# A change to a kernel

A Trainium2 kernel in raw Bass for eight cores. Each change is traced through the code before it is run; then its result is given, and at the end why.

## The inputs

From the reference program:

~~~python
kernel_name = 'mk_sandwich_d1_jaxref_1024_65b3a4'
def setup_inputs(seed: int = 0):
    np.random.seed(seed)
    _w = jnp.asarray
    def _L0_attn_setup():
        import jax, jax.numpy as jnp
        import numpy as np
        B, L, D = (32, 2048, 1024)
        key = jax.random.key(seed)
        ks = jax.random.split(key, 6)
        x = jax.random.normal(ks[0], (B, L, D), dtype=jnp.float32)
        lam0 = jax.random.uniform(ks[1], (D,), minval=0.7, maxval=0.9, dtype=jnp.float32)
        lambda_log = jnp.log(lam0)
        gamma = jnp.ones((D,), dtype=jnp.float32)
        scale = 1.0 / np.sqrt(D)
        W_in = jax.random.normal(ks[2], (D, D), dtype=jnp.float32) * scale
        b_in = jnp.zeros((D,), dtype=jnp.float32)
        W_out = jax.random.normal(ks[3], (D, D), dtype=jnp.float32) * scale
        b_out = jnp.zeros((D,), dtype=jnp.float32)
        return {'x': x, 'lambda_log': lambda_log, 'gamma': gamma, 'W_in': W_in, 'b_in': b_in, 'W_out': W_out, 'b_out': b_out}
    _L0_attn_in = _L0_attn_setup()
    def _L0_ffn_setup():
        import jax, jax.numpy as jnp
        import numpy as np
        EMBED_DIM = 1024
        HIDDEN = 4 * EMBED_DIM
        BATCH, SEQ = (4, 4096)
        EPS = 1e-05
        def _quant_weight(w):
            s = jnp.clip(jnp.mean(jnp.abs(w)), EPS, None)
            wq = jnp.clip(jnp.round(w / s), -1.0, 1.0) * s
            return w + jax.lax.stop_gradient(wq - w)
        def _quant_act(x):
            scale = 127.0 / jnp.clip(jnp.max(jnp.abs(x), axis=-1, keepdims=True), EPS, None)
            xq = jnp.clip(jnp.round(x * scale), -128.0, 127.0) / scale
            return x + jax.lax.stop_gradient(xq - x)
        def _bitlinear(x, w):
            return jnp.einsum('bsi,oi->bso', _quant_act(x), _quant_weight(w))
        key = jax.random.key(seed)
        k1, k2, k3 = jax.random.split(key, 3)
        x = jax.random.normal(k1, (BATCH, SEQ, EMBED_DIM), dtype=jnp.float32)
        w1 = jax.random.normal(k2, (HIDDEN, EMBED_DIM), dtype=jnp.float32) * (1.0 / np.sqrt(EMBED_DIM))
        w2 = jax.random.normal(k3, (EMBED_DIM, HIDDEN), dtype=jnp.float32) * (1.0 / np.sqrt(HIDDEN))
        return {'x': x, 'w1': w1, 'w2': w2}
    _L0_ffn_in = _L0_ffn_setup()
    _d = {
        "L0_attn_x": _L0_attn_in["x"],
        "L0_attn_lambda_log": _L0_attn_in["lambda_log"],
        "L0_attn_gamma": _L0_attn_in["gamma"],
        "L0_attn_W_in": _L0_attn_in["W_in"],
        "L0_attn_b_in": _L0_attn_in["b_in"],
        "L0_attn_W_out": _L0_attn_in["W_out"],
        "L0_attn_b_out": _L0_attn_in["b_out"],
        "L0_ffn_w1": _L0_ffn_in["w1"],
        "L0_ffn_w2": _L0_ffn_in["w2"],
    }
    _x0 = _d["L0_attn_x"]
    _d["L0_attn_x"] = jax.random.normal(jax.random.fold_in(jax.random.key(seed), 1), (32, 2048, 1024), dtype=_x0.dtype)
    del _x0
    return _d
~~~

## The kernel

This version passes the check below. Parts that the changes do not touch are left out, as marked.

~~~python
import contextlib
import numpy as np
import concourse.bass as bass
import concourse.mybir as mybir
from concourse.bass_utils import run_bass_kernel_spmd
F32 = mybir.dt.float32
F32R = mybir.dt.float32r
BF16 = mybir.dt.bfloat16
F16 = mybir.dt.float16
FP8 = mybir.dt.float8e4
ALU = mybir.AluOpType
AF = mybir.ActivationFunctionType
AX = mybir.AxisListType
NCORES = 8
EPS = 1e-5
MAGIC = 1536.0
def build_program(NB=4, L=2048, D=1024, H=4096):
    R = NB * L
    NT = R // 128
    TA = 512
    NBLK = R // TA
    TPB = TA // 128
    SEGB = L // TA
    DT = D // 128
    HT = H // 128
    NCH = D * H // (128 * 1024)
    nc = bass.Bass("TRN2", target_bir_lowering=False)
    x_d = nc.dram_tensor("x", [R, D], F32, kind="ExternalInput").ap()
    win_d = nc.dram_tensor("winT", [128, DT * D], F32, kind="ExternalInput").ap()
    wout_d = nc.dram_tensor("woutT", [128, DT * D], F32, kind="ExternalInput").ap()
    vec_d = nc.dram_tensor("vecs", [128, 3 * DT], F32, kind="ExternalInput").ap()
    bout_d = nc.dram_tensor("b_out", [128, D], F32, kind="ExternalInput").ap()
    w1_d = nc.dram_tensor("w1T", [128, DT * H], F32, kind="ExternalInput").ap()
    w2_d = nc.dram_tensor("w2T", [128, HT * D], F32, kind="ExternalInput").ap()
    id_d = nc.dram_tensor("ident", [128, 128], F32, kind="ExternalInput").ap()
    y_d = nc.dram_tensor("y", [R, D], F32, kind="ExternalOutput").ap()
    ao_d = nc.dram_tensor("aoscr", [R, D], F32, kind="Internal").ap()
    ABS2, TERN1, TERN2 = (16, 44), (18, 44), (44, 63)
    def spread(c, span):
        return span[0] + (c * (span[1] - span[0])) // NCH
    def abs_chunks(t):
        return [c for c in range(2 * NCH)
                if (c // 2 if c < NCH else spread(c - NCH, ABS2)) == t]
    def tern_chunks(t):
        return [q for q in range(2 * NCH)
                if spread(q % NCH, TERN1 if q < NCH else TERN2) == t]
    NS1, NS2 = 8, 3
    loads = []
    for t in range(TERN2[0]):
        loads += [("abs", a) for a in abs_chunks(t)]
        loads += [("tern", q) for q in tern_chunks(t)]
    load_no = {what: n for n, what in enumerate(loads)}
    SUMB = (4, 11)
    es = contextlib.ExitStack()
    with es:
        def sb(name, shape, dt, stack=es):
            return stack.enter_context(nc.sbuf_tensor(name, shape, dt))
        def ps(name, shape, stack):
            return stack.enter_context(nc.psum_tensor(name, shape, F32))
        def S(name):
            return es.enter_context(nc.semaphore(name))
# ... lines 62 to 107 left out
        with contextlib.ExitStack() as st:
            wi_stg = sb("wi_stg", [128, DT * D], F32, st)
            stg = [sb(f"stg{i}", [128, 1024], F32, st) for i in range(NS1)]
        w1q = sb("w1q", [128, DT * H], FP8)
        w2q = sb("w2q", [128, HT * D], FP8)
        with contextlib.ExitStack() as pa:
            xr = [sb(f"xr{i}", [128, D], F32, pa) for i in range(4)]
            wst = [sb(f"wst{i}", [128, 1024], F32, pa) for i in range(3)]
            lnT = sb("lnT", [128, DT * TA], F32R, pa)
# ... lines 117 to 119 left out
            gu = [sb(f"gu{i}", [128, TA], F32, pa) for i in range(2)]
            ao = [sb(f"ao{i}", [128, D], F32, pa) for i in range(2)]
            pst = [ps(f"pst{i}", [128, 512], pa) for i in range(2)]
            psu = [ps(f"psu{i}", [128, TA], pa) for i in range(2)]
            psa = [ps(f"psa{i}", [128, D], pa) for i in range(2)]
        xb = [None, None]
        ab = [None, None]
        lb = [None, None]
        r2 = [None] * 6
        xb[0] = sb("xb0", [128, D], F32)
        ab[0] = sb("ab0", [128, D], F32)
        lb[0] = sb("lb0", [128, D], F32)
        cb = sb("cb", [128, D], F32)
        y16 = sb("y16", [128, H], F16)
        r2[5] = sb("r2_5", [128, D], F32)
        xb[1] = sb("xb1", [128, D], F32)
        ab[1] = sb("ab1", [128, D], F32)
        lb[1] = sb("lb1", [128, D], F32)
        for i in range(5):
            r2[i] = sb(f"r2_{i}", [128, D], F32)
        qdT = [sb(f"qdT{i}", [128, D], BF16) for i in range(2)]
        qd = [sb(f"qd{i}", [128, D], BF16) for i in range(2)]
        q16 = sb("q16", [128, D], F16)
        pad1 = sb("pad1", [128, 1536], F32)
        hb = sb("hb", [128, H], F32)
        qh = sb("qh", [128, H], BF16)
        qhT = [sb(f"qhT{i}", [128, H], BF16) for i in range(2)]
        t4 = [sb(f"t4_{i}", [128, D], F32) for i in range(2)]
        psh = [ps(f"psh{i}", [128, 1024], es) for i in range(3)]
        psf = ps("psf", [128, D], es)
        lnT3 = lnT[:].rearrange("p (k t) -> p k t", k=DT)
        yT3 = yT[:].rearrange("p (k t) -> p k t", k=DT)
        winT4 = winT[:].rearrange("p (k j m) -> p k j m", k=DT, j=DT)
        woutT3 = woutT[:].rearrange("p (k d) -> p k d", k=DT)
        w1q3 = w1q[:].rearrange("p (j h) -> p j h", j=DT)
        w2q3 = w2q[:].rearrange("p (i d) -> p i d", i=HT)
        qdT3 = [q[:].rearrange("p (j t) -> p j t", j=DT) for q in qdT]
        qhT3 = [q[:].rearrange("p (i t) -> p i t", i=HT) for q in qhT]
        vec_ld = S("vec_ld")
        id_ld = S("id_ld")
        bout_ld = S("bout_ld")
        wi_ld = [S(f"wi_ld{k}") for k in range(DT)]
        wo_ld = [S(f"wo_ld{k}") for k in range(DT)]
        x_ld = [S(f"x_ld{i}") for i in range(4)]
        stg_ld = [S(f"stg_ld{i}") for i in range(NS1)]
        wst_ld = [S(f"wst_ld{i}") for i in range(NS2)]
        ao_st = [S(f"ao_st{i}") for i in range(2)]
        xb_ld = [S(f"xb_ld{i}") for i in range(2)]
        ab_ld = [S(f"ab_ld{i}") for i in range(2)]
        qdT_ld = [S(f"qdT_ld{i}") for i in range(2)]
        qhT_ld = [[S(f"qhT_ld{i}{h}") for h in range(2)] for i in range(2)]
        y_st = [S(f"y_st{i}") for i in range(2)]
        s_cst = S("s_cst")
        s_lam = S("s_lam")
        s_gb = S("s_gb")
# ... lines 175 to 184 left out
        s_gu = S("s_gu")
        s_y = S("s_y")
        s_a = S("s_a")
        s_ao = S("s_ao")
        s_abs = S("s_abs")
        s_red = S("s_red")
# ... lines 191 to 221 left out
        blk = es.enter_context(nc.Block())
        def rows(t):
            return slice(128 * t, 128 * (t + 1))
        @blk.gpsimd
        def _(g):
            pm = 0
            g.memset(ones[:], 1.0)
            g.memset(magic[:], MAGIC)
            g.memset(zerov[:], 0.0)
            g.memset(mxh[:], EPS)
            g.memset(mhalf[:], -0.5).then_inc(s_cst)
            for t in range(4):
                g.dma_start(xr[t][:], x_d[rows(t), :]).then_inc(x_ld[t], 16)
            g.wait_ge(s_cst, 1)
            def stats1(t):
                nonlocal pm
                g.wait_ge(s_st1, t + 1)
                i = t % 4
                g.tensor_scalar(ve1[:, i:i + 1], mv1[:, 2 * i + 1:2 * i + 2], EPS, None,
                                op0=ALU.add).then_inc(s_pm)
                pm += 1
                g.wait_ge(s_pm, pm)
                g.tensor_tensor(rstd1[:, t:t + 1], ve1[:, i:i + 1], mhalf[:],
                                op=ALU.pow).then_inc(s_pm)
                pm += 1
                g.wait_ge(s_pm, pm)
                g.tensor_scalar(nb1[:, t:t + 1], mv1[:, 2 * i:2 * i + 1],
                                rstd1[:, t:t + 1], -1.0, op0=ALU.mult,
                                op1=ALU.mult).then_inc(s_rs1)
            def load_x(t):
                g.wait_ge(s_tp, 2 * (t - 3))
                g.dma_start(xr[t % 4][:], x_d[rows(t), :]).then_inc(x_ld[t % 4], 16)
            def store_ao(t):
                g.wait_ge(s_ao, t + 1)
                g.dma_start(ao_d[rows(t), :], ao[t % 2][:]).then_inc(ao_st[t % 2], 16)
            for t in range(TPB):
                stats1(t)
            for t in range(TPB):
                load_x(TPB + t)
            stats1(TPB)
            stats1(TPB + 1)
            for b in range(NBLK - 1):
                n1 = TPB * (b + 1)
                n2 = TPB * (b + 2)
                stats1(n1 + 2)
                stats1(n1 + 3)
                if b + 2 < NBLK:
                    load_x(n2)
                    load_x(n2 + 1)
                    load_x(n2 + 2)
                store_ao(TPB * b)
                if b + 2 < NBLK:
                    load_x(n2 + 3)
                store_ao(TPB * b + 1)
                if b + 2 < NBLK:
                    stats1(n2)
                store_ao(TPB * b + 2)
                if b + 2 < NBLK:
                    stats1(n2 + 1)
                store_ao(TPB * b + 3)
            def stats2(t):
                nonlocal pm
                i = t % 2
                g.wait_ge(s_st2, t + 1)
                g.tensor_scalar(ve2[:, i:i + 1], mv2[:, 2 * i + 1:2 * i + 2], EPS, None,
                                op0=ALU.add).then_inc(s_pm)
                pm += 1
                g.wait_ge(s_pm, pm)
                if t >= 2:
                    g.wait_ge(s_t2, t - 1)
                g.tensor_tensor(rstd2[:, i:i + 1], ve2[:, i:i + 1], mhalf[:],
                                op=ALU.pow).then_inc(s_pm)
                pm += 1
                g.wait_ge(s_pm, pm)
                g.tensor_scalar(nb2[:, i:i + 1], mv2[:, 2 * i:2 * i + 1],
                                rstd2[:, i:i + 1], -1.0, op0=ALU.mult,
                                op1=ALU.mult).then_inc(s_rs2)
            def stats3(t):
                nonlocal pm
                i = t % 2
                g.wait_ge(s_st3, t + 1)
                g.tensor_scalar(ve3[:, i:i + 1], mv3[:, 2 * i + 1:2 * i + 2], EPS, None,
                                op0=ALU.add).then_inc(s_pm)
                pm += 1
                g.wait_ge(s_pm, pm)
                if t >= 2:
                    g.wait_ge(s_m3, 4 * (t - 1))
                g.tensor_tensor(rstd3[:, i:i + 1], ve3[:, i:i + 1], mhalf[:], op=ALU.pow)
                if t >= 2:
                    g.wait_ge(s_c, t - 1)
                g.tensor_scalar(nm3[:, i:i + 1], mv3[:, 2 * i:2 * i + 1], -1.0, None,
                                op0=ALU.mult).then_inc(s_rs3)
# ... lines 314 to 338 left out
            def load_xa(t):
                if t >= 2:
                    g.wait_ge(s_r2, t - 1)
                elif t == 0:
                    g.wait_ge(s_tp, 2 * NT)
                else:
                    g.wait_ge(s_u, DT * NBLK)
                g.wait_ge(ao_st[t % 2], 16 * (t // 2 + 1))
                g.dma_start(xb[t % 2][:], x_d[rows(t), :]).then_inc(xb_ld[t % 2], 16)
                g.dma_start(ab[t % 2][:], ao_d[rows(t), :]).then_inc(ab_ld[t % 2], 16)
            def store_y(t):
                g.wait_ge(s_out, t + 1)
                g.dma_start(y_d[rows(t), :], t4[t % 2][:]).then_inc(y_st[t % 2], 16)
            load_xa(0)
            stats2(0)
            load_xa(1)
            store_ao(NT - 4)
            stats3(0)
            store_ao(NT - 3)
            load_xa(2)
            stats2(1)
            store_ao(NT - 2)
            stats3(1)
            store_ao(NT - 1)
            for s in range(NT + 3):
                if s + 3 < NT:
                    load_xa(s + 3)
                if 0 <= s - 3:
                    statsf(s - 3)
                    store_y(s - 3)
                if s + 2 < NT:
                    stats2(s + 2)
                    stats3(s + 2)
            g.wait_ge(y_st[0], 16 * (NT // 2))
            g.wait_ge(y_st[1], 16 * (NT // 2))
        @blk.sync
        def _(s):
            for k in range(DT):
                s.dma_start(wi_stg[:, 1024 * k:1024 * (k + 1)],
                            win_d[:, 1024 * k:1024 * (k + 1)]).then_inc(wi_ld[k], 16)
            for k in range(DT):
                s.dma_start(stg[k][:], wout_d[:, 1024 * k:1024 * (k + 1)]
                            ).then_inc(wo_ld[k], 16)
            for n, (what, c) in enumerate(loads):
                if n < NS1:
                    s.wait_ge(s_woc, n + 1)
                elif loads[n - NS1][0] == "abs":
                    s.wait_ge(s_abs, loads[n - NS1][1] + 1)
                else:
                    s.wait_ge(s_tern, loads[n - NS1][1] + 1)
                src = w1_d if c < NCH else w2_d
                cc = c % NCH
                s.dma_start(stg[n % NS1][:], src[:, 1024 * cc:1024 * (cc + 1)]
                            ).then_inc(stg_ld[n % NS1], 16)
            for c in range(NCH):
                if c >= NS2:
                    s.wait_ge(s_tern, NCH + c - NS2 + 1)
                s.dma_start(wst[c % NS2][:], w2_d[:, 1024 * c:1024 * (c + 1)]
                            ).then_inc(wst_ld[c % NS2], 16)
            def transpose_qd(t):
                s.wait_ge(s_qd, t + 1)
                if t >= 2:
                    s.wait_ge(s_h, 4 * (t - 1))
                s.dma_start_transpose(qdT3[t % 2], qd[t % 2][:]
                                      ).then_inc(qdT_ld[t % 2], 16)
            def transpose_qh(t):
                for hf in range(2):
                    s.wait_ge(s_qh, 2 * t + hf + 1)
                    if t >= 2:
                        s.wait_ge(s_f, t - 1)
                    s.dma_start_transpose(
                        qhT3[t % 2][:, 16 * hf:16 * (hf + 1), :],
                        qh[:, 2048 * hf:2048 * (hf + 1)]
                    ).then_inc(qhT_ld[t % 2][hf], 16)
            transpose_qd(0)
            for sl in range(NT + 1):
                if sl >= 1:
                    transpose_qh(sl - 1)
                if sl + 1 < NT:
                    transpose_qd(sl + 1)
        @blk.tensor
        def _(t):
            def transposes(ta):
                t.wait_ge(s_ln1, ta + 1)
                for hf in range(2):
                    grp = 2 * ta + hf
                    if grp >= 2:
                        t.wait_ge(s_lte, grp - 1)
                    mm = None
                    for r in range(4):
                        k = 4 * hf + r
                        mm = t.transpose(pst[hf][:, 128 * r:128 * (r + 1)],
                                         xr[ta % 4][:, 128 * k:128 * (k + 1)], ident[:])
                    mm.then_inc(s_tp)
            def w_out(b, tt):
                ta = TPB * b + tt
                if ta >= 2:
                    t.wait_ge(s_ao, ta - 1)
                mm = None
                for k in range(DT):
                    for hf in range(2):
                        mm = t.matmul(psa[ta % 2][:, 512 * hf:512 * (hf + 1)],
                                      yT3[:, k, 128 * tt:128 * (tt + 1)],
                                      woutT3[:, k, 512 * hf:512 * (hf + 1)],
                                      start=(k == 0), stop=(k == DT - 1))
                mm.then_inc(s_a)
            t.wait_ge(id_ld, 16)
            for tt in range(TPB):
                transposes(tt)
            for b in range(NBLK):
                t.wait_ge(s_lte, 2 * TPB * (b + 1))
                for k in range(DT):
# ... lines 451 to 455 left out
                    mm = None
                    for j in range(DT):
                        mm = t.matmul(psu[c % 2][:], winT4[:, k, j, :], lnT3[:, j, :],
                                      start=(j == 0), stop=(j == DT - 1))
                    mm.then_inc(s_u)
                if b in SUMB:
                    w = SUMB.index(b)
                    t.wait_ge(s_red, w + 1)
                    t.matmul(pst[0][:, 0:1], ones[:], rsum[:, w:w + 1],
                             start=True, stop=True).then_inc(s_sum)
                    t.wait_ge(s_sc, w + 1)
                if b + 1 < NBLK:
                    transposes(TPB * (b + 1))
                    transposes(TPB * (b + 1) + 1)
                if b == 0:
                    t.wait_ge(s_woc, DT)
                t.wait_ge(s_y, DT * (b + 1))
                w_out(b, 0)
                if b + 1 < NBLK:
                    transposes(TPB * (b + 1) + 2)
                w_out(b, 1)
                if b + 1 < NBLK:
                    transposes(TPB * (b + 1) + 3)
                w_out(b, 2)
                w_out(b, 3)
            def ffn1(ta):
                t.wait_ge(qdT_ld[ta % 2], 16 * (ta // 2 + 1))
                for c in range(4):
                    q = 4 * ta + c
                    if q >= 3:
                        t.wait_ge(s_gel, q - 2)
                    if q == 2:
                        t.wait_ge(s_ao, NT)
                    mm = None
                    for j in range(DT):
                        for hf in range(2):
                            mm = t.matmul(
                                psh[q % 3][:, 512 * hf:512 * (hf + 1)], qdT3[ta % 2][:, j, :],
                                w1q3[:, j, 1024 * c + 512 * hf:1024 * c + 512 * (hf + 1)],
                                start=(j == 0), stop=(j == DT - 1))
                    mm.then_inc(s_h)
# ... lines 497 to 510 left out
                mm.then_inc(s_f)
            t.wait_ge(s_tern, 2 * NCH)
            for s in range(NT + 2):
                if s < NT:
                    ffn1(s)
                if s >= 2:
                    ffn2(s - 2)
        @blk.vector
        def _(v):
            def stats1(t):
                o = 12 * (t % 2)
                v.wait_ge(x_ld[t % 4], 16 * (t // 4 + 1))
                if t >= 2:
                    v.wait_ge(s_st1, t - 1)
                v.bn_stats(bn1[:, o:o + 6], xr[t % 4][:, 0:512])
                v.bn_stats(bn1[:, o + 6:o + 12], xr[t % 4][:, 512:1024]).then_inc(s_bn1)
                v.wait_ge(s_bn1, t + 1)
                if t >= 4:
                    v.wait_ge(s_rs1, t - 3)
                i = t % 4
                v.bn_aggr(mv1[:, 2 * i:2 * i + 2], bn1[:, o:o + 12]).then_inc(s_st1)
            def scan(b, k):
                c = DT * b + k
                v.wait_ge(s_gu, c + 1)
                if b >= 1:
                    v.wait_ge(s_y, c - DT + 1)
                init = 0.0 if b % SEGB == 0 else yT3[:, k, TA - 1:TA]
                v.tensor_tensor_scan(yT3[:, k, :], lamx[:, k:k + 1].to_broadcast([128, TA]),
                                     gu[c % 2][:], init, op0=ALU.mult,
                                     op1=ALU.add).then_inc(s_y)
            def ternary(q):
                v.wait_ge(s_thr, q // NCH + 1)
                if q < NCH:
                    n = load_no["tern", q]
                    src = stg[n % NS1]
                    dst = w1q[:, 1024 * q:1024 * (q + 1)]
                    v.wait_ge(stg_ld[n % NS1], 16 * (n // NS1 + 1))
                else:
                    c = q - NCH
                    src = wst[c % NS2]
                    dst = w2q[:, 1024 * c:1024 * (c + 1)]
                    v.wait_ge(wst_ld[c % NS2], 16 * (c // NS2 + 1))
                i = q // NCH
                v.tensor_scalar(dst, src[:], thr[:, i:i + 1], None, op0=ALU.is_gt,
                                saturate=False).then_inc(s_gt)
                v.wait_ge(s_gt, q + 1)
                v.scalar_tensor_tensor(dst, src[:], nthr[:, i:i + 1], dst, op0=ALU.is_lt,
                                       op1=ALU.subtract, reverse1=True,
                                       saturate=False).then_inc(s_tern)
            v.wait_ge(vec_ld, 16)
            v.tensor_tensor(gbv[:], vecs[:, DT:2 * DT], vecs[:, 2 * DT:3 * DT],
                            op=ALU.mult).then_inc(s_gb)
            v.wait_ge(s_lam, 1)
            for t in range(TPB):
                stats1(t)
            for k in range(DT):
                v.wait_ge(wi_ld[k], 16)
                v.tensor_copy(winT[:, 1024 * k:1024 * (k + 1)],
                              wi_stg[:, 1024 * k:1024 * (k + 1)]).then_inc(s_wic)
            stats1(TPB)
            stats1(TPB + 1)
            for b in range(NBLK - 1):
                n1 = TPB * (b + 1)
                n2 = TPB * (b + 2)
                if b in SUMB:
                    i = SUMB.index(b)
                    v.wait_ge(s_abs, NCH * (i + 1))
                    v.tensor_reduce(rsum[:, i:i + 1], racc[:, NCH * i:NCH * (i + 1)],
                                    axis=AX.X, op=ALU.add).then_inc(s_red)
                scan(b, 0)
                scan(b, 1)
                stats1(n1 + 2)
                scan(b, 2)
                scan(b, 3)
                stats1(n1 + 3)
                for k in range(4, DT):
                    scan(b, k)
                if b in SUMB:
                    i = SUMB.index(b)
                    v.wait_ge(s_sum, i + 1)
                    v.tensor_scalar(sw[:, i:i + 1], pst[0][:, 0:1], 1.0 / (D * H), EPS,
                                    op0=ALU.mult, op1=ALU.max).then_inc(s_sc)
                    v.wait_ge(s_sc, i + 1)
                    v.tensor_scalar(thr[:, i:i + 1], sw[:, i:i + 1], 0.5, None,
                                    op0=ALU.mult)
                    v.tensor_scalar(nthr[:, i:i + 1], sw[:, i:i + 1], -0.5, None,
                                    op0=ALU.mult).then_inc(s_thr)
                for tt in range(TPB):
                    for q in tern_chunks(TPB * b + tt):
                        if q == 0:
                            v.wait_ge(s_wic, DT)
                        if q == NCH:
                            v.wait_ge(s_abs, 2 * NCH)
                            v.wait_ge(s_tern, NCH)
                        ternary(q)
                if b + 2 < NBLK:
                    stats1(n2)
                    stats1(n2 + 1)
            def residual(t):
                i = t % 2
                o = 12 * i
                v.wait_ge(ab_ld[i], 16 * (t // 2 + 1))
                v.tensor_tensor(ab[i][:], ab[i][:], bout[:], op=ALU.add).then_inc(s_ab)
                v.wait_ge(s_ab, t + 1)
                v.wait_ge(s_l1b, t + 1)
                v.tensor_tensor(ab[i][:], ab[i][:], lb[i][:], op=ALU.add).then_inc(s_at)
                v.wait_ge(s_at, t + 1)
                v.bn_stats(bn2[:, o:o + 6], ab[i][:, 0:512])
                v.bn_stats(bn2[:, o + 6:o + 12], ab[i][:, 512:1024]).then_inc(s_bn2)
                v.wait_ge(s_bn2, t + 1)
                if t >= 2:
                    v.wait_ge(s_rs2, t - 1)
                v.bn_aggr(mv2[:, 2 * i:2 * i + 2], bn2[:, o:o + 12]).then_inc(s_st2)
            def r2_of(t):
                i = t % 2
                o = 12 * i
                v.wait_ge(s_t2, t + 1)
                if t >= 6:
                    v.wait_ge(s_out, t - 5)
                v.tensor_tensor(r2[t % 6][:], lb[i][:], xb[i][:], op=ALU.add).then_inc(s_r2)
                v.wait_ge(s_r2, t + 1)
                v.bn_stats(bn3[:, o:o + 6], r2[t % 6][:, 0:512])
                v.bn_stats(bn3[:, o + 6:o + 12], r2[t % 6][:, 512:1024]).then_inc(s_bn3)
                v.wait_ge(s_bn3, t + 1)
                if t >= 2:
                    v.wait_ge(s_rs3, t - 1)
                v.bn_aggr(mv3[:, 2 * i:2 * i + 2], bn3[:, o:o + 12]).then_inc(s_st3)
            def scale3(t):
                i = t % 2
                v.wait_ge(s_c, t + 1)
                v.tensor_reduce(mx3[:, i:i + 1], cb[:], axis=AX.X, op=ALU.max,
                                apply_absolute_value=True).then_inc(s_m3)
                v.wait_ge(s_m3, 4 * t + 1)
                v.tensor_scalar(cl3[:, i:i + 1], mx3[:, i:i + 1], rstd3[:, i:i + 1], EPS,
                                op0=ALU.mult, op1=ALU.max).then_inc(s_m3)
                v.wait_ge(s_m3, 4 * t + 2)
                v.tensor_scalar(g3[:, t % 4:t % 4 + 1], cl3[:, i:i + 1], sw[:, 0:1],
                                1.0 / 127.0, op0=ALU.mult, op1=ALU.mult)
                v.reciprocal(iv3[:, i:i + 1], cl3[:, i:i + 1]).then_inc(s_m3)
                v.wait_ge(s_m3, 4 * t + 3)
                v.tensor_scalar(a3[:, i:i + 1], iv3[:, i:i + 1], 127.0, rstd3[:, i:i + 1],
                                op0=ALU.mult, op1=ALU.mult).then_inc(s_m3)
            def quant3(t):
                v.wait_ge(s_q16, t + 1)
                if t >= 2:
                    v.wait_ge(qdT_ld[t % 2], 16 * (t // 2))
                v.tensor_scalar(qd[t % 2][:], q16[:], -MAGIC, None,
                                op0=ALU.add).then_inc(s_qd)
            def max_h(t, c):
                v.wait_ge(s_gel, 4 * t + c + 1)
                if c == 0 and t >= 1:
                    v.wait_ge(s_mh, 8 * t)
                v.tensor_reduce(mxh[:, c:c + 1], hb[:, 1024 * c:1024 * (c + 1)], axis=AX.X,
                                op=ALU.max, apply_absolute_value=True).then_inc(s_mh)
# ... lines 665 to 679 left out
            def quant4(t, hf):
                v.wait_ge(s_y16, 2 * t + hf + 1)
                if t >= 1:
                    v.wait_ge(qhT_ld[(t - 1) % 2][hf], 16 * ((t - 1) // 2 + 1))
                sl = slice(2048 * hf, 2048 * (hf + 1))
                v.tensor_scalar(qh[:, sl], y16[:, sl], -MAGIC, None,
                                op0=ALU.add).then_inc(s_qh)
            def stats_f(t):
                i = t % 2
                o = 12 * i
                v.wait_ge(s_f, t + 1)
                v.bn_stats(bnf[:, o:o + 6], psf[:, 0:512])
                v.bn_stats(bnf[:, o + 6:o + 12], psf[:, 512:1024]).then_inc(s_bnf)
                v.wait_ge(s_bnf, t + 1)
                if t >= 2:
                    v.wait_ge(s_rsf, t - 1)
                v.bn_aggr(mvf[:, 2 * i:2 * i + 2], bnf[:, o:o + 12]).then_inc(s_stf)
            def out(t):
                v.wait_ge(s_t4, t + 1)
                v.tensor_tensor(t4[t % 2][:], t4[t % 2][:], r2[t % 6][:],
                                op=ALU.add).then_inc(s_out)
            v.wait_ge(bout_ld, 16)
            v.wait_ge(s_cst, 1)
            scan(NBLK - 1, 0)
            scan(NBLK - 1, 1)
            scan(NBLK - 1, 2)
            residual(0)
            for k in range(3, DT):
                scan(NBLK - 1, k)
            r2_of(0)
            for tt in range(TPB):
                for q in tern_chunks(NT - TPB + tt):
                    ternary(q)
            scale3(0)
            residual(1)
            quant3(0)
            r2_of(1)
            for s in range(NT + 3):
                if s >= 3:
                    stats_f(s - 3)
                if s + 1 < NT:
                    scale3(s + 1)
                if s < NT:
                    max_h(s, 0)
                if s >= 3:
                    out(s - 3)
                if s + 1 < NT:
                    quant3(s + 1)
                if s < NT:
                    max_h(s, 1)
                if s + 2 < NT:
                    residual(s + 2)
                if s < NT:
                    max_h(s, 2)
                    max_h(s, 3)
                    scale4(s)
                if s + 2 < NT:
                    r2_of(s + 2)
                if s < NT:
                    quant4(s, 0)
                    quant4(s, 1)
        @blk.scalar
        def _(a):
            a.dma_start(ident[:], id_d).then_inc(id_ld, 16)
            a.dma_start(vecs[:], vec_d).then_inc(vec_ld, 16)
            a.dma_start(bout[:], bout_d).then_inc(bout_ld, 16)
            a.wait_ge(s_cst, 1)
            a.wait_ge(vec_ld, 16)
            a.activation(lamx[:], vecs[:, 0:DT], AF.Exp, bias=zerov[:],
                         scale=1.0).then_inc(s_lam)
            def ln1(t):
                a.wait_ge(s_rs1, t + 1)
                a.activation(xr[t % 4][:], xr[t % 4][:], AF.Identity, bias=nb1[:, t:t + 1],
                             scale=rstd1[:, t:t + 1]).then_inc(s_ln1)
            def evac(t):
                tt = t % TPB
                for hf in range(2):
                    a.wait_ge(s_tp, 2 * t + hf + 1)
                    a.activation(
                        lnT3[:, 4 * hf:4 * hf + 4, 128 * tt:128 * (tt + 1)],
                        pst[hf][:].rearrange("p (q r) -> p q r", q=4),
                        AF.Identity, bias=zerov[:], scale=1.0).then_inc(s_lte)
            def gamma_u(b, k):
                c = DT * b + k
                a.wait_ge(s_u, c + 1)
                if c >= 2:
                    a.wait_ge(s_y, c - 1)
                a.activation(gu[c % 2][:], psu[c % 2][:], AF.Identity, bias=gbv[:, k:k + 1],
                             scale=vecs[:, DT + k:DT + k + 1]).then_inc(s_gu)
            def abs_sum(c):
                n = load_no["abs", c]
                a.wait_ge(stg_ld[n % NS1], 16 * (n // NS1 + 1))
                a.activation(stg[n % NS1][:], stg[n % NS1][:], AF.Abs, bias=zerov[:],
                             scale=1.0, accum_out=racc[:, c:c + 1]).then_inc(s_abs)
            def attn_out(t):
                a.wait_ge(s_a, t + 1)
                if t >= 2:
                    a.wait_ge(ao_st[t % 2], 16 * (t // 2))
                a.activation(ao[t % 2][:], psa[t % 2][:], AF.Identity, bias=zerov[:],
                             scale=1.0).then_inc(s_ao)
            def w_out_copy(k):
                a.wait_ge(wo_ld[k], 16)
                a.activation(woutT[:, 1024 * k:1024 * (k + 1)],
                             stg[k][:], AF.Identity, bias=zerov[:], scale=1.0).then_inc(s_woc)
            for t in range(TPB):
                ln1(t)
                evac(t)
            a.wait_ge(s_gb, 1)
            for b in range(NBLK - 1):
                n1 = TPB * (b + 1)
                ch = [c for tt in range(TPB) for c in abs_chunks(TPB * b + tt)]
                half = len(ch) // 2
                gamma_u(b, 0)
                gamma_u(b, 1)
                ln1(n1)
                gamma_u(b, 2)
                ln1(n1 + 1)
                gamma_u(b, 3)
                gamma_u(b, 4)
                if b == 0:
                    for k in range(DT):
                        w_out_copy(k)
                ln1(n1 + 2)
                gamma_u(b, 5)
                for c in ch[:half]:
                    abs_sum(c)
                gamma_u(b, 6)
                ln1(n1 + 3)
                gamma_u(b, 7)
                evac(n1)
                evac(n1 + 1)
                for c in ch[half:half + 2]:
                    abs_sum(c)
                attn_out(n1 - 4)
                evac(n1 + 2)
                for c in ch[half + 2:half + 3]:
                    abs_sum(c)
                attn_out(n1 - 3)
                evac(n1 + 3)
                for c in ch[half + 3:]:
                    abs_sum(c)
                attn_out(n1 - 2)
                attn_out(n1 - 1)
            def ln1_again(t):
                a.wait_ge(xb_ld[t % 2], 16 * (t // 2 + 1))
                if t >= 2:
                    a.wait_ge(s_r2, t - 1)
                a.activation(lb[t % 2][:], xb[t % 2][:], AF.Identity, bias=nb1[:, t:t + 1],
                             scale=rstd1[:, t:t + 1]).then_inc(s_l1b)
            def ln2(t):
                i = t % 2
                a.wait_ge(s_rs2, t + 1)
                a.activation(lb[i][:], ab[i][:], AF.Identity, bias=nb2[:, i:i + 1],
                             scale=rstd2[:, i:i + 1]).then_inc(s_t2)
            def centre(t):
                i = t % 2
                a.wait_ge(s_rs3, t + 1)
                if t >= 1:
                    a.wait_ge(s_q16, t)
                a.activation(cb[:], r2[t % 6][:], AF.Identity, bias=nm3[:, i:i + 1],
                             scale=1.0).then_inc(s_c)
            def round3(t):
                a.wait_ge(s_m3, 4 * t + 4)
                if t >= 1:
                    a.wait_ge(s_qd, t)
                a.activation(q16[:], cb[:], AF.Identity, bias=magic[:],
                             scale=a3[:, t % 2:t % 2 + 1]).then_inc(s_q16)
            def gelu(t, c):
                q = 4 * t + c
                a.wait_ge(s_h, q + 1)
                if t >= 1 and c == 0:
                    a.wait_ge(s_y16, 2 * t)
                a.activation(hb[:, 1024 * c:1024 * (c + 1)], psh[q % 3][:], AF.Gelu,
                             bias=zerov[:], scale=g3[:, t % 4:t % 4 + 1]).then_inc(s_gel)
            def round4(t, hf):
                sl = slice(2048 * hf, 2048 * (hf + 1))
                a.wait_ge(s_mh, 8 * t + 7)
                if t >= 1:
                    a.wait_ge(s_qh, 2 * (t - 1) + hf + 1)
                a.activation(y16[:, sl], hb[:, sl], AF.Identity, bias=magic[:],
                             scale=a4[:, t % 2:t % 2 + 1]).then_inc(s_y16)
            def ln4(t):
                i = t % 2
                a.wait_ge(s_rsf, t + 1)
                if t >= 2:
                    a.wait_ge(y_st[i], 16 * (t // 2))
                a.activation(t4[i][:], psf[:], AF.Identity, bias=B4[:, i:i + 1],
                             scale=A4[:, i:i + 1]).then_inc(s_t4)
            gamma_u(NBLK - 1, 0)
            gamma_u(NBLK - 1, 1)
            ln1_again(0)
            for k in range(2, 6):
                gamma_u(NBLK - 1, k)
            ln2(0)
            gamma_u(NBLK - 1, 6)
            gamma_u(NBLK - 1, 7)
            attn_out(NT - 4)
            centre(0)
            ln1_again(1)
            attn_out(NT - 3)
            round3(0)
            ln2(1)
            attn_out(NT - 2)
            attn_out(NT - 1)
            for s in range(NT + 3):
                if s + 1 < NT:
                    centre(s + 1)
                if s < NT:
                    gelu(s, 0)
                if s >= 3:
                    ln4(s - 3)
                if s + 1 < NT:
                    round3(s + 1)
                if s < NT:
                    gelu(s, 1)
                if s + 2 < NT:
# ... lines 896 to 905 left out
_NC_CACHE = {}
def kernel(L0_attn_x, L0_attn_lambda_log, L0_attn_gamma, L0_attn_W_in,
# ... lines 908 to 914 left out
    DT, HT = Df // 128, Hf // 128
# ... lines 916 to 919 left out
    def vec(a):
        return np.asarray(a, dtype=np.float32).reshape(DT, 128).T
# ... lines 922 to 951 left out
~~~

## The check

Each version is built for the chip and then run in the instruction-level simulator with its race detector on. The run must end, and the outputs must be finite and agree with the reference within bounds. A version can fail by a data race, a semaphore race, a deadlock, NaN or inf, wrong values, a read of memory that it has not written, or a refusal by the build. The simulator fills memory that was never written with NaN and refuses most reads of bytes that still belong to an earlier tile. The race detector takes semaphore waits and drains, with what follows from them, as order. Queue order serves between TensorE's matmuls and transposes, except in the row-tile case below; on another engine it does not order a compute instruction's write after an earlier compute instruction's read, whatever the distance. It also counts as data races, when nothing orders them, two engines on one PSUM bank and 32-partition quadrant, reads included; two matmuls from different row tiles of one tiling mode into one bank and quadrant; and two Pool instructions in which different Q7 cores both read or both write the same 16 partitions, the cores being counted from each operand's start partition. A wait on an engine's compute instruction covers its earlier compute instructions. Most reads of SBUF or PSUM bytes last written under another tensor's name are refused, padding included.

## Change 1, to the kernel above

~~~diff
--- before.py
+++ after.py
@@ -35,7 +35,7 @@
     id_d = nc.dram_tensor("ident", [128, 128], F32, kind="ExternalInput").ap()
     y_d = nc.dram_tensor("y", [R, D], F32, kind="ExternalOutput").ap()
     ao_d = nc.dram_tensor("aoscr", [R, D], F32, kind="Internal").ap()
-    ABS2, TERN1, TERN2 = (16, 44), (18, 44), (44, 63)
+    ABS2, TERN1, TERN2 = (16, 44), (18, 44), (44, 60)
     def spread(c, span):
         return span[0] + (c * (span[1] - span[0])) // NCH
     def abs_chunks(t):
@@ -45,6 +45,7 @@
         return [q for q in range(2 * NCH)
                 if spread(q % NCH, TERN1 if q < NCH else TERN2) == t]
     NS1, NS2 = 8, 3
+    FLIGHT = 3
     loads = []
     for t in range(TERN2[0]):
         loads += [("abs", a) for a in abs_chunks(t)]
@@ -131,11 +132,11 @@
         lb[0] = sb("lb0", [128, D], F32)
         cb = sb("cb", [128, D], F32)
         y16 = sb("y16", [128, H], F16)
-        r2[5] = sb("r2_5", [128, D], F32)
+        r2[0] = sb("r2_0", [128, D], F32)
         xb[1] = sb("xb1", [128, D], F32)
         ab[1] = sb("ab1", [128, D], F32)
         lb[1] = sb("lb1", [128, D], F32)
-        for i in range(5):
+        for i in range(1, 6):
             r2[i] = sb(f"r2_{i}", [128, D], F32)
         qdT = [sb(f"qdT{i}", [128, D], BF16) for i in range(2)]
         qd = [sb(f"qd{i}", [128, D], BF16) for i in range(2)]
@@ -160,6 +161,7 @@
         bout_ld = S("bout_ld")
         wi_ld = [S(f"wi_ld{k}") for k in range(DT)]
         wo_ld = [S(f"wo_ld{k}") for k in range(DT)]
+        x0_ld = [S(f"x0_ld{i}") for i in range(4)]
         x_ld = [S(f"x_ld{i}") for i in range(4)]
         stg_ld = [S(f"stg_ld{i}") for i in range(NS1)]
         wst_ld = [S(f"wst_ld{i}") for i in range(NS2)]
@@ -230,8 +232,6 @@
             g.memset(zerov[:], 0.0)
             g.memset(mxh[:], EPS)
             g.memset(mhalf[:], -0.5).then_inc(s_cst)
-            for t in range(4):
-                g.dma_start(xr[t][:], x_d[rows(t), :]).then_inc(x_ld[t], 16)
             g.wait_ge(s_cst, 1)
             def stats1(t):
                 nonlocal pm
@@ -251,34 +251,21 @@
             def load_x(t):
                 g.wait_ge(s_tp, 2 * (t - 3))
                 g.dma_start(xr[t % 4][:], x_d[rows(t), :]).then_inc(x_ld[t % 4], 16)
-            def store_ao(t):
-                g.wait_ge(s_ao, t + 1)
-                g.dma_start(ao_d[rows(t), :], ao[t % 2][:]).then_inc(ao_st[t % 2], 16)
             for t in range(TPB):
                 stats1(t)
             for t in range(TPB):
                 load_x(TPB + t)
             stats1(TPB)
-            stats1(TPB + 1)
             for b in range(NBLK - 1):
                 n1 = TPB * (b + 1)
                 n2 = TPB * (b + 2)
+                stats1(n1 + 1)
                 stats1(n1 + 2)
                 stats1(n1 + 3)
                 if b + 2 < NBLK:
-                    load_x(n2)
-                    load_x(n2 + 1)
-                    load_x(n2 + 2)
-                store_ao(TPB * b)
-                if b + 2 < NBLK:
-                    load_x(n2 + 3)
-                store_ao(TPB * b + 1)
-                if b + 2 < NBLK:
+                    for tt in range(TPB):
+                        load_x(n2 + tt)
                     stats1(n2)
-                store_ao(TPB * b + 2)
-                if b + 2 < NBLK:
-                    stats1(n2 + 1)
-                store_ao(TPB * b + 3)
             def stats2(t):
                 nonlocal pm
                 i = t % 2
@@ -351,15 +338,11 @@
                 g.dma_start(y_d[rows(t), :], t4[t % 2][:]).then_inc(y_st[t % 2], 16)
             load_xa(0)
             stats2(0)
+            stats3(0)
             load_xa(1)
-            store_ao(NT - 4)
-            stats3(0)
-            store_ao(NT - 3)
+            stats2(1)
             load_xa(2)
-            stats2(1)
-            store_ao(NT - 2)
             stats3(1)
-            store_ao(NT - 1)
             for s in range(NT + 3):
                 if s + 3 < NT:
                     load_xa(s + 3)
@@ -373,7 +356,9 @@
             g.wait_ge(y_st[1], 16 * (NT // 2))
         @blk.sync
         def _(s):
-            for k in range(DT):
+            for t in range(0, TPB, 2):
+                s.dma_start(xr[t][:], x_d[rows(t), :]).then_inc(x0_ld[t], 16)
+            for k in range(0, DT, 2):
                 s.dma_start(wi_stg[:, 1024 * k:1024 * (k + 1)],
                             win_d[:, 1024 * k:1024 * (k + 1)]).then_inc(wi_ld[k], 16)
             for k in range(DT):
@@ -386,6 +371,9 @@
                     s.wait_ge(s_abs, loads[n - NS1][1] + 1)
                 else:
                     s.wait_ge(s_tern, loads[n - NS1][1] + 1)
+                if n >= FLIGHT:
+                    m = n - FLIGHT
+                    s.wait_ge(stg_ld[m % NS1], 16 * (m // NS1 + 1))
                 src = w1_d if c < NCH else w2_d
                 cc = c % NCH
                 s.dma_start(stg[n % NS1][:], src[:, 1024 * cc:1024 * (cc + 1)]
@@ -436,6 +424,8 @@
                     t.wait_ge(s_ao, ta - 1)
                 mm = None
                 for k in range(DT):
+                    if tt == 0:
+                        t.wait_ge(s_y, DT * b + k + 1)
                     for hf in range(2):
                         mm = t.matmul(psa[ta % 2][:, 512 * hf:512 * (hf + 1)],
                                       yT3[:, k, 128 * tt:128 * (tt + 1)],
@@ -464,20 +454,12 @@
                     t.matmul(pst[0][:, 0:1], ones[:], rsum[:, w:w + 1],
                              start=True, stop=True).then_inc(s_sum)
                     t.wait_ge(s_sc, w + 1)
-                if b + 1 < NBLK:
-                    transposes(TPB * (b + 1))
-                    transposes(TPB * (b + 1) + 1)
                 if b == 0:
                     t.wait_ge(s_woc, DT)
-                t.wait_ge(s_y, DT * (b + 1))
-                w_out(b, 0)
-                if b + 1 < NBLK:
-                    transposes(TPB * (b + 1) + 2)
-                w_out(b, 1)
-                if b + 1 < NBLK:
-                    transposes(TPB * (b + 1) + 3)
-                w_out(b, 2)
-                w_out(b, 3)
+                for tt in range(TPB):
+                    if b + 1 < NBLK:
+                        transposes(TPB * (b + 1) + tt)
+                    w_out(b, tt)
             def ffn1(ta):
                 t.wait_ge(qdT_ld[ta % 2], 16 * (ta // 2 + 1))
                 for c in range(4):
@@ -519,7 +501,10 @@
         def _(v):
             def stats1(t):
                 o = 12 * (t % 2)
-                v.wait_ge(x_ld[t % 4], 16 * (t // 4 + 1))
+                if t < 4:
+                    v.wait_ge(x0_ld[t], 16)
+                else:
+                    v.wait_ge(x_ld[t % 4], 16 * (t // 4))
                 if t >= 2:
                     v.wait_ge(s_st1, t - 1)
                 v.bn_stats(bn1[:, o:o + 6], xr[t % 4][:, 0:512])
@@ -568,7 +553,6 @@
                 v.tensor_copy(winT[:, 1024 * k:1024 * (k + 1)],
                               wi_stg[:, 1024 * k:1024 * (k + 1)]).then_inc(s_wic)
             stats1(TPB)
-            stats1(TPB + 1)
             for b in range(NBLK - 1):
                 n1 = TPB * (b + 1)
                 n2 = TPB * (b + 2)
@@ -578,13 +562,14 @@
                     v.tensor_reduce(rsum[:, i:i + 1], racc[:, NCH * i:NCH * (i + 1)],
                                     axis=AX.X, op=ALU.add).then_inc(s_red)
                 scan(b, 0)
+                stats1(n1 + 1)
                 scan(b, 1)
-                stats1(n1 + 2)
                 scan(b, 2)
                 scan(b, 3)
-                stats1(n1 + 3)
+                stats1(n1 + 2)
                 for k in range(4, DT):
                     scan(b, k)
+                stats1(n1 + 3)
                 if b in SUMB:
                     i = SUMB.index(b)
                     v.wait_ge(s_sum, i + 1)
@@ -605,7 +590,6 @@
                         ternary(q)
                 if b + 2 < NBLK:
                     stats1(n2)
-                    stats1(n2 + 1)
             def residual(t):
                 i = t % 2
                 o = 12 * i
@@ -704,15 +688,15 @@
             scan(NBLK - 1, 1)
             scan(NBLK - 1, 2)
             residual(0)
-            for k in range(3, DT):
-                scan(NBLK - 1, k)
+            scan(NBLK - 1, 3)
+            scan(NBLK - 1, 4)
+            scan(NBLK - 1, 5)
             r2_of(0)
-            for tt in range(TPB):
-                for q in tern_chunks(NT - TPB + tt):
-                    ternary(q)
+            scan(NBLK - 1, 6)
+            scan(NBLK - 1, 7)
             scale3(0)
+            quant3(0)
             residual(1)
-            quant3(0)
             r2_of(1)
             for s in range(NT + 3):
                 if s >= 3:
@@ -740,8 +724,13 @@
                     quant4(s, 1)
         @blk.scalar
         def _(a):
+            for t in range(1, TPB, 2):
+                a.dma_start(xr[t][:], x_d[rows(t), :]).then_inc(x0_ld[t], 16)
             a.dma_start(ident[:], id_d).then_inc(id_ld, 16)
             a.dma_start(vecs[:], vec_d).then_inc(vec_ld, 16)
+            for k in range(1, DT, 2):
+                a.dma_start(wi_stg[:, 1024 * k:1024 * (k + 1)],
+                            win_d[:, 1024 * k:1024 * (k + 1)]).then_inc(wi_ld[k], 16)
             a.dma_start(bout[:], bout_d).then_inc(bout_ld, 16)
             a.wait_ge(s_cst, 1)
             a.wait_ge(vec_ld, 16)
@@ -777,6 +766,9 @@
                     a.wait_ge(ao_st[t % 2], 16 * (t // 2))
                 a.activation(ao[t % 2][:], psa[t % 2][:], AF.Identity, bias=zerov[:],
                              scale=1.0).then_inc(s_ao)
+            def store_ao(t):
+                a.wait_ge(s_ao, t + 1)
+                a.dma_start(ao_d[rows(t), :], ao[t % 2][:]).then_inc(ao_st[t % 2], 16)
             def w_out_copy(k):
                 a.wait_ge(wo_ld[k], 16)
                 a.activation(woutT[:, 1024 * k:1024 * (k + 1)],
@@ -788,37 +780,43 @@
             for b in range(NBLK - 1):
                 n1 = TPB * (b + 1)
                 ch = [c for tt in range(TPB) for c in abs_chunks(TPB * b + tt)]
-                half = len(ch) // 2
+                half = len(ch) // 2 if b else 0
                 gamma_u(b, 0)
                 gamma_u(b, 1)
-                ln1(n1)
-                gamma_u(b, 2)
+                if b >= 1:
+                    store_ao(n1 - 5)
+                for k in range(2, DT - 1):
+                    gamma_u(b, k)
+                    for c in ch[k - 2:k - 1] if k < 2 + half else ():
+                        abs_sum(c)
+                    if b == 0 and k >= 4:
+                        w_out_copy(2 * (k - 4))
+                        w_out_copy(2 * (k - 4) + 1)
+                    if k == 5:
+                        ln1(n1)
+                gamma_u(b, DT - 1)
+                if b == 0:
+                    for k in range(6, DT):
+                        w_out_copy(k)
+                evac(n1)
                 ln1(n1 + 1)
-                gamma_u(b, 3)
-                gamma_u(b, 4)
-                if b == 0:
-                    for k in range(DT):
-                        w_out_copy(k)
-                ln1(n1 + 2)
-                gamma_u(b, 5)
-                for c in ch[:half]:
-                    abs_sum(c)
-                gamma_u(b, 6)
-                ln1(n1 + 3)
-                gamma_u(b, 7)
-                evac(n1)
-                evac(n1 + 1)
+                attn_out(n1 - 4)
                 for c in ch[half:half + 2]:
                     abs_sum(c)
-                attn_out(n1 - 4)
-                evac(n1 + 2)
+                store_ao(n1 - 4)
+                evac(n1 + 1)
+                ln1(n1 + 2)
+                attn_out(n1 - 3)
                 for c in ch[half + 2:half + 3]:
                     abs_sum(c)
-                attn_out(n1 - 3)
-                evac(n1 + 3)
+                store_ao(n1 - 3)
+                evac(n1 + 2)
+                ln1(n1 + 3)
+                attn_out(n1 - 2)
                 for c in ch[half + 3:]:
                     abs_sum(c)
-                attn_out(n1 - 2)
+                store_ao(n1 - 2)
+                evac(n1 + 3)
                 attn_out(n1 - 1)
             def ln1_again(t):
                 a.wait_ge(xb_ld[t % 2], 16 * (t // 2 + 1))
@@ -867,20 +865,25 @@
                              scale=A4[:, i:i + 1]).then_inc(s_t4)
             gamma_u(NBLK - 1, 0)
             gamma_u(NBLK - 1, 1)
+            store_ao(NT - 5)
             ln1_again(0)
-            for k in range(2, 6):
+            for k in range(2, 5):
                 gamma_u(NBLK - 1, k)
             ln2(0)
-            gamma_u(NBLK - 1, 6)
-            gamma_u(NBLK - 1, 7)
+            for k in range(5, 8):
+                gamma_u(NBLK - 1, k)
+            centre(0)
             attn_out(NT - 4)
-            centre(0)
+            round3(0)
+            store_ao(NT - 4)
             ln1_again(1)
             attn_out(NT - 3)
-            round3(0)
             ln2(1)
+            store_ao(NT - 3)
             attn_out(NT - 2)
+            store_ao(NT - 2)
             attn_out(NT - 1)
+            store_ao(NT - 1)
             for s in range(NT + 3):
                 if s + 1 < NT:
                     centre(s + 1)
~~~

### Trace

1. The diff in order.
 - `TERN2` becomes (44, 60); `FLIGHT = 3` is added.
 - `r2[0]` and `r2[5]` swap places in SBUF.
 - New `x0_ld[0..3]`; the first four x loads move from gpsimd to sync (even t) and scalar (odd t). Odd `wi_stg` loads move to scalar.
 - gpsimd: `store_ao` leaves, `stats1` and `load_x` are reordered, and so is the tail.
 - sync: loads of `stg` wait on `stg_ld` of load n-3.
 - tensor: `w_out` tt 0 waits `s_y` per k; transposes and `w_out` alternate.
 - vector: `stats1` waits change, `stats1(n1+1..3)` shift, the tail loses its ternaries and is reordered.
 - scalar: `store_ao` arrives; the block loop and the tail are reordered.

2. Constants: R = 8192, NT = 64, NBLK = 16, TPB = 4, DT = 8, NCH = 32. With the new span, chunk c of w2 falls at t = 44 + c//2, at most 59. The vector loop to b = 14 covers t = 0..59, so q = 62, 63 run at t = 59. Dropping the tail ternaries loses none, and `t.wait_ge(s_tern, 2 * NCH)` still reaches 64. `loads` uses only `TERN2[0]`, unchanged.

3. SBUF overlay. Stack `pa` begins with `xr` (16 KiB), `wst` (12 KiB), `lnT` (16 KiB). Over it come `xb0, ab0, lb0, cb` on `xr`, `y16` (8 KiB) on `wst0, wst1`, and the next 4 KiB on `wst2`. That is now `r2_0`. Then `xb1, ab1, lb1, r2_1` lie on `lnT`. `r2_2..5` occupy the same bytes that `r2_1..4` did, with a tensor of lines 117 to 119, left out, beneath; they are now first written one tile later in number. Sizes are unchanged.

4. Can `r2_of(0)` write `wst2` while a ternary still reads it? The last chunk in slot 2 is c = 29, q = 61. Vector queue order does not order that write. But `ternary(63)` does `v.wait_ge(s_gt, q + 1)` with 64, and that increment covers both instructions of q = 61. The DMA into slot 2 was awaited through `wst_ld[2]`, and no later load uses it. Closed. `r2_of(0)` no longer needs `s_u` of 128, so running it before scans 6 and 7 is safe.

5. `r2_of(1)` writes the last quarter of `lnT`. It waits `s_t2 >= 2`; behind it stand `ln2(1)`, `stats2(1)`, `residual(1)`, `ab_ld[1]`, and `load_xa(1)` with `g.wait_ge(s_u, DT * NBLK)`. All reads of `lnT` are finished.

6. Early x loads. `x0_ld[t]` is used once, to 16. For t = 4, `x_ld[0]` has one increment of 16 and `t // 4` is 1; for t = 63, 15 loads match 15. `load_x(4)` overwrites `xr[0]` after `s_tp >= 2`, which follows `x0_ld`, `ln1` and the transposes. The split `wi_stg` loads keep one semaphore each.

7. `stats1` order: both sides run 0..4, then n1+1, n1+2, n1+3, n2. At b = 13, n2 = 60; at b = 14 come 61, 62, 63. Every tile appears once, in the same order on both engines.
 Can gpsimd stick? In block b, `load_x(n2+3)` needs `s_tp >= 2*n2`, the transposes of n1..n1+3, whose `rstd1` was issued earlier in the same iteration. Vector's `stats1(n1+3)` needs a load issued in the iteration before. No cycle.

8. PE against scalar. PE: T(n1), w_out 0, T(n1+1), w_out 1, and so on. Scalar: evac(n1), ln1(n1+1), attn_out(n1-4), evac(n1+1), ln1(n1+2), attn_out(n1-3), and so on. T(n1+1) needs evac(n1) and ln1(n1+1), both earlier; T(n1+2) needs evac(n1+1) and ln1(n1+2), which of PE's work need nothing behind T(n1+1). The two orders interlock without a loop. At b = 0, all eight `w_out_copy` precede evac(4), so PE's `s_woc` wait ahead of T(4) is met.
 evac(n1) overwrites `lnT` after `s_tp`, which covers the earlier u matmuls.

9. `w_out` per k: the wait is `DT * b + k + 1`; k = 7 reaches 8(b+1), so tt 1..3 are covered by PE order. The next block's scan waits `s_gu`, behind `s_u` of matmuls issued after these `w_out`s. `psa` reuse still waits `s_ao >= ta - 1`.

10. `store_ao` on scalar: b = 0 stores 0, 1, 2; b = 1 starts with 3; b = 14 stores 55..58; the tail does 59..63. `attn_out(61)` needs `ao_st[1] >= 480`, the 30 odd stores to 59: issued. `store_ao` waits `s_ao`, so issue order is not being trusted for the data. Two stores never share a semaphore in flight, as `attn_out(t)` awaits the store of t-2.

11. abs and loads. b = 0: half = 0, ch has 8, sliced 0:2, 2:3, 3:8. b = 1: half = 4, taken at k = 2..5. b = 4: five chunks, half = 2. b >= 11: none. Order is kept, as the `s_abs` counts require.
 Could a late abs need a `stg` slot held by a ternary of its own block? That ternary needs scan(b,7) and stats1(n1+3), not late scalar work; `gamma_u(b,7)` precedes the late abs. The early abs need slots of the previous block at most. The `FLIGHT` wait is met by DMA completion alone: n = 3 waits load 0 to 16, and load m+8 is not yet issued.

12. SUMB, b = 4: PE writes `pst[0]` after `s_lte >= 40`, so evac is out; vector reads it; PE waits `s_sc` before T(20). Vector now runs `stats1(n1+3)` first, whose load hangs on the previous block. No cycle and no bank conflict.

13. Tail. Vector: scan 2, residual(0), scans 3..5, r2_of(0), scans 6, 7, scale3(0), quant3(0), residual(1). Scalar: gamma 0, 1, ln1_again(0), gamma 2..4, ln2(0), gamma 5..7, centre(0), attn_out(60), round3(0), ln1_again(1), attn_out(61), ln2(1). gamma 4 needs `s_y >= 123`, scan 2; gamma 7 needs 126, scan 5. r2_of(0) needs ln2(0), already issued. centre(0) needs `stats3(0)`, which gpsimd now runs before `load_xa(1)`. scale3(0) follows centre(0), quant3(0) follows round3(0), residual(1) needs ln1_again(1) after it. All advance.
 round3(0) and quant3(0) come after `gamma_u(15,7)` awaited `s_u` of 128. If `winT` lies under `q16` and `qd`, its reads are over.

14. Left-out lines 451 to 455, `scale4`, `statsf` and `ffn2` are untouched by the diff. The few new semaphores add little against the 256 on the core that the Trainium skill states, of which some are reserved.

15. Forecast: no fault found. The riskiest new access is `r2_of(0)` on `wst2`, closed by `v.wait_ge(s_gt, q + 1)` in `ternary(63)`; next is the scalar/PE interlock, which traces through. A pass is expected.

Verdict before the run: it passes the check (chance of passing: 86 in 100).

### Result

The version passed the check. It also gave the right result on a Trainium2 chip.

## Why change 1 passed

A near version deadlocked:

~~~text
DeadlockException: Deadlock detected!
simulate(): machine quiescent with 5 timeline(s) still parked — deadlock:
  Core 0: ACT waits for SP, SP waits for ACT.
  Core 0: ACT is stuck at I-20565 (EventSemaphore, just before kernel.py:761): stg_ld0 (Sem127) is 0 and must be >= 16. SP I-2551 (DMACopy, kernel.py:379) would add 16, but comes 1 instruction after I-2550, where SP is stuck; 11 more instructions would add to it.
  Core 0: SP is stuck at I-2550 (EventSemaphore, just before kernel.py:379): s_woc (Sem156) is 0 and must be >= 1. ACT I-20568 (Activation, kernel.py:774) would add 1, but comes 3 instructions after I-20565, where ACT is stuck; 7 more instructions would add to it.
[cut]
~~~

From that version to this one:

~~~diff
--- before.py
+++ after.py
@@ -781,5 +781,5 @@
                 n1 = TPB * (b + 1)
                 ch = [c for tt in range(TPB) for c in abs_chunks(TPB * b + tt)]
-                half = len(ch) // 2
+                half = len(ch) // 2 if b else 0
                 gamma_u(b, 0)
                 gamma_u(b, 1)
@@ -790,11 +790,12 @@
                     for c in ch[k - 2:k - 1] if k < 2 + half else ():
                         abs_sum(c)
-                    if b == 0:
-                        w_out_copy(k - 2)
+                    if b == 0 and k >= 4:
+                        w_out_copy(2 * (k - 4))
+                        w_out_copy(2 * (k - 4) + 1)
                     if k == 5:
                         ln1(n1)
                 gamma_u(b, DT - 1)
                 if b == 0:
-                    for k in range(5, DT):
+                    for k in range(6, DT):
                         w_out_copy(k)
                 evac(n1)
~~~

The place that could most easily have broken is block 0 on scalar, where `w_out_copy` and `abs_sum` share the `stg` buffers. Sync issues load n into `stg` for n < 8 only after `s.wait_ge(s_woc, n + 1)`, and only `w_out_copy` raises `s_woc`. The first eight loads are abs chunks 0 to 7, and `abs_sum(0)` waits on `stg_ld[0]`. So on scalar's in-order queue copy 0 must stand before abs 0.

The line that keeps this is `half = len(ch) // 2 if b else 0`. At b = 0 it takes no abs chunk in the `gamma_u` loop. The copies are placed 0,1 at k = 4, 2,3 at k = 5, 4,5 at k = 6, then 6,7. All eight precede `ch[half:half + 2]`.

In the near version half is 4, so k = 2 runs `abs_sum(0)` ahead of `w_out_copy(k - 2)`. Its message names the circle: ACT at `stg_ld0` needs SP I-2551; SP at I-2550 needs `s_woc` from ACT I-20568, three instructions after the stuck I-20565.

The rule comes from the code's waits and the message. The original kernel ran all eight `w_out_copy` before `ch[:half]`.

The trace in hindsight. Two details are false, and neither touches the verdict. Step 1 says that `r2[0]` and `r2[5]` swap places; `r2_0` takes the place of `r2_5`, and `r2_1..5` take those of `r2_0..4`, as step 3 has it. Step 7 puts the `rstd1` of n1..n1+3 in the same iteration; that of n1 was issued earlier, by `stats1(n2)` of the iteration before or by `stats1(TPB)`, which closes the wait all the same. Steps 8 and 11 came nearest to the decision: step 8 places all eight `w_out_copy` before evac(4), and step 11 has half = 0 at b = 0. Recounted, both hold. Yet no step joins `s_woc` to `stg_ld`; step 11 tests slots against ternaries and the previous block's loads, not against the copies of block 0, so the cycle shown by the near version was avoided without being named. The ending picked `r2_of(0)` on `wst2`, which does close at `v.wait_ge(s_gt, q + 1)`.

Step 3's lower overlay and step 13's "If `winT` lies under" rest on left-out lines; step 14 sets `scale4`, `statsf` and `ffn2` aside. The pass settles these for the simulator, and the chip gave the right result.

To carry over. When work that reuses a staging buffer is moved within one engine's queue, check that the instruction freeing the buffer stands before that queue's first wait on the buffer's next load.
